# Two-layer graph network: relational messages, gated update, MLP, scatter-added neighbour sums

A Trainium2 kernel in raw Bass, and a series of changes to it. Each change is traced through the code, then its result is given.

The kernel handles 25 tiles of 128 nodes with one program per engine, ordered only by semaphores. In the first phase each tile of `xr` gets statistics on DVE (`stats0`), a scale and bias on Pool (`scale_bias0`), a normalised row on ACT (`norm_row`) and two products on PE, and the sync engine stores the resulting messages to `msg_table`. Seven of those tiles also carry slots, in which PE and DVE turn the edge lists and weights and fill `ctrl`. The messages are then gathered per edge group and added into `aggT`, gates and an MLP update the nodes, and Pool scatter-adds rows into the four `acc` tables. A last pass over pairs of tiles sums these tables and writes `out`.

## The inputs

The reference program's inputs, by name, type and shape:

~~~text
x: float32 [3125, 256]
src: int32 [53125]
dst: int32 [53125]
edge_type_2: int32 [53125]
edge_weight: float32 [53125]
L0_gnn_W_rel: float32 [2, 256, 256]
L0_gnn_b_rel: float32 [2, 256]
L0_gnn_W_ih: float32 [1024, 256]
L0_gnn_b_ih: float32 [1024]
L0_gnn_b_hh: float32 [1024]
L0_gnn_W1: float32 [128, 256]
L0_gnn_b1: float32 [128]
L0_gnn_W2: float32 [128, 128]
L0_gnn_b2: float32 [128]
L0_gnn_W3: float32 [256, 128]
L0_gnn_b3: float32 [256]
L1_gnn_W1: float32 [256, 256]
L1_gnn_b1: float32 [256]
L1_gnn_W2: float32 [256, 256]
L1_gnn_b2: float32 [256]
L1_gnn_eps: float32 [1]
L1_gnn_offset: float32 [256]
L1_gnn_scale: float32 [256]
~~~

## The kernel

This version passes the check below. Parts that the changes do not touch are left out, as marked.

~~~python
from contextlib import ExitStack
import concourse.bass as bass
from concourse import mybir
P = 128
F32 = mybir.dt.float32
I32 = mybir.dt.int32
ALU = mybir.AluOpType
ACT = mybir.ActivationFunctionType
AX = mybir.AxisListType
GROUP = 8
ACCS = 4
LAG = 3
def gnn_kernel(nc, x, src, dst, edge_type_2, edge_weight, W_rel, b_rel, W_ih, b_ih, b_hh, W1, b1, W2, b2,
               W3, b3, G_W1, G_b1, G_W2, G_b2, G_eps, G_offset, G_scale, out):
    NODES, D = x.shape
    EDGES = src.shape[0]
    NT = -(-NODES // P)
    LAST = NODES - (NT - 1) * P
    ET = -(-EDGES // P)
    NG = ET // GROUP
    NPAIR = NG // 2
    ROWS = NT * P + P
    KD = D // P
    assert D == 256 and NG * GROUP == ET and NG % 2 == 0 and ET <= 512 and NPAIR == NT + 1
    assert ROWS == 26 * P and b1.shape[0] == P
    EC = -(-ET // P)
    FULL = (EC - 1) * P
    RT = ET - FULL
    PART = EDGES - (ET - 1) * P
    ZROW = 2 * NODES
    FLAG = NG
    ctx = ExitStack()
    with ctx:
        def sb(name, shape, dt=F32):
            return ctx.enter_context(nc.sbuf_tensor(name, shape, dt))
        def sem(name):
            return ctx.enter_context(nc.semaphore(name))
        msg_table = nc.dram_tensor("msg_table", [2 * NODES + 1, D], F32).ap()
        g_table = nc.dram_tensor("g_table", [ROWS, D], F32).ap()
        acc = [nc.dram_tensor(f"acc{k}", [ROWS, D], F32).ap() for k in range(ACCS)]
# ... lines 41 to 50 left out
        zeros = sb("zeros", [P, D])
        rel_raw = sb("rel_raw", [P, 2, KD, D])
        relT = sb("relT", [P, 2, KD, D])
        ih_raw = sb("ih_raw", [P, 6, D])
# ... lines 55 to 63 left out
        NB = 22
# ... lines 65 to 67 left out
        gate_half = sb("gate_half", [P, 8])
        brel_b = sb("brel_b", [P, 2, D])
        b3_row = sb("b3_row", [1, D])
        b2_row = sb("b2_row", [1, D])
# ... lines 72 to 74 left out
        eps_b = sb("eps_b", [P, 1])
        xr = sb("xr", [P, NT, D])
        aggT = sb("aggT", [P, KD, ROWS])
        e_int = sb("e_int", [P, 3, EC, P], I32)
        e_w = sb("e_w", [P, EC, P])
        e_f = sb("e_f", [P, 3, EC, P])
        srcT = sb("srcT", [P, ET])
        dstT = sb("dstT", [P, ET])
# ... lines 83 to 136 left out
        def pair_of(buffer, slot):
            return buffer.rearrange("p a b -> p (a b)")[:, slot * 2 * D:(slot + 1) * 2 * D].rearrange("p (u d) -> p u d", u=2)
# ... lines 139 to 146 left out
        bank = [ctx.enter_context(nc.psum_tensor(f"bank{i}", [P, 512], F32)) for i in range(8)]
        s_xin = [sem(f"s_xin{i}") for i in range(3)]
        s_edges = sem("s_edges"); s_wrel = sem("s_wrel"); s_bias = sem("s_bias"); s_wts = sem("s_wts")
        s_pad = sem("s_pad"); s_zero = sem("s_zero"); s_zrow = sem("s_zrow"); s_aggz = sem("s_aggz")
        s_const = sem("s_const"); s_const_step = sem("s_const_step")
        s_relps = sem("s_relps"); s_relT = sem("s_relT")
        s_ef = sem("s_ef"); s_eps_ps = sem("s_eps_ps"); s_eT = sem("s_eT")
        s_base_ps = sem("s_base_ps"); s_base = sem("s_base"); s_prep = sem("s_prep")
        s_viol = sem("s_viol"); s_ctrl = sem("s_ctrl"); s_gidx = sem("s_gidx")
# ... lines 156 to 180 left out
        s_sstaged = [sem(f"s_sstaged{b}") for b in range(2)]
        g_staged2 = sem("g_staged2"); g_gathered2 = sem("g_gathered2")
        f_loaded = [sem(f"f_loaded{q}") for q in range(2)]
        l_s23 = sem("l_s23"); l_s01 = sem("l_s01"); l_tot = sem("l_tot"); l_turned = sem("l_turned")
        l_rT = sem("l_rT"); l_prod = sem("l_prod"); l_r = sem("l_r"); l_stats = sem("l_stats")
        l_aggr = sem("l_aggr"); l_veps = sem("l_veps"); l_rstd = sem("l_rstd"); l_mrs = sem("l_mrs")
        l_nbias = sem("l_nbias"); l_n = sem("l_n"); l_q = sem("l_q"); l_out = sem("l_out")
        l_stored = [sem(f"l_stored{q}") for q in range(2)]
        go_aggr = sem("go_aggr"); go_scale = sem("go_scale"); go_gather = sem("go_gather")
        go_windows = sem("go_windows"); go_stage = sem("go_stage")
        block = ctx.enter_context(nc.Block())
        NPT = (NT + 1) // 2
        assert NT == 2 * NPT - 1 and NPT % 2 == 1
        X_LOADS = [(0, 3), (3, 10), (10, NT - 1)]
        LEAD = X_LOADS[0][1]
        MID = 8
        N_CLEARED = 16 * (NT * (ACCS - 1) + ACCS + 2)
        NSLOT = 7
        def flag_of(e):
            e.wait_ge(s_ctrl, 2)
            return e.value_load(ctrl[0:1, FLAG:FLAG + 1], min_val=0, max_val=1)
        @block.sync
        def _(sp):
            def load_x(n):
                a, b = X_LOADS[n]
                sp.dma_start(xr[:, a:b, :], x[a * P:b * P, :].rearrange("(t p) d -> p t d", p=P)).then_inc(s_xin[n], 16)
            load_x(0)
            for r in range(2):
                sp.dma_start(rel_raw[:, r], W_rel[r].rearrange("(c p) i -> p c i", p=P)).then_inc(s_wrel, 16)
            sp.wait_ge(s_bias, 16 * 6)
            load_x(1)
            load_x(2)
            sp.wait_ge(s_pad, 3)
            sp.dma_start(xr[0:LAST, NT - 1, :], x[(NT - 1) * P:NODES, :]).then_inc(s_xin[2], 16)
            for n, a in enumerate((src, dst, edge_type_2, edge_weight)):
                e, c = (e_int[:, n], None) if n < 3 else (e_w, None)
                sp.dma_start(e[:, 0:EC - 1, :], a[0:FULL * P].rearrange("(c p e) -> p c e", p=P, e=P)).then_inc(s_edges, 16)
                sp.dma_start(e[0:RT - 1, EC - 1, :], a[FULL * P:(ET - 1) * P].rearrange("(p e) -> p e", e=P)).then_inc(s_edges, 16)
                sp.dma_start(e[RT - 1:RT, EC - 1, 0:PART], a[(ET - 1) * P:EDGES].unsqueeze(0)).then_inc(s_edges, 16)
                if n < 2:
                    sp.dma_start(e[RT - 1:RT, EC - 1, PART:P], a[EDGES - (P - PART):EDGES].unsqueeze(0)).then_inc(s_edges, 16)
            loads = [(ih_raw[:, 0:2, :], W_ih[0:D, :].rearrange("(c p) i -> p c i", p=P)),
                     (ih_raw[:, 2:6, :], W_ih[2 * D:4 * D, :].rearrange("(c p) i -> p c i", p=P)),
                     (w1_raw[:, :], W1), (w2_raw[:, :], W2),
                     (w3_raw[:, :, :], W3.rearrange("(c p) i -> p c i", p=P)),
                     (gw1[:, :, :], G_W1.rearrange("(k p) o -> p k o", p=P)),
                     (gw2[:, :, :], G_W2.rearrange("(k p) o -> p k o", p=P)),
                     (b3_row[:, :], b3.unsqueeze(0)),
                     (b2_row[:, :], G_b2.unsqueeze(0)),
                     (gb1_b[:, :], G_b1.unsqueeze(0).to_broadcast([P, D])),
                     (scale_b[:, :], G_scale.unsqueeze(0).to_broadcast([P, D])),
                     (offset_b[:, :], G_offset.unsqueeze(0).to_broadcast([P, D])),
                     (eps_b[:, :], G_eps.unsqueeze(0).to_broadcast([P, 1]))]
            assert len(loads) == N_WTS
            sp.dma_start(msg_table[ZROW:ZROW + 1, :], zeros[0:1, :]).then_inc(s_zrow, 16)
            def store_messages(t, rows):
                for r in range(2):
                    sp.wait_ge(s_yrow, t * 2 + (r + 1))
                    sp.dma_start(msg_table[bass.ds(t * P + r * NODES, rows), :],
                                 yrow[0:rows, r, :]).then_inc(s_ystored[r], 16)
            for t in range(4):
                store_messages(t, P)
                for to, of in loads[t::4]:
                    sp.dma_start(to, of).then_inc(s_wts, 16)
            with sp.Fori(4, NT - 1) as t:
                store_messages(t, P)
            sp.wait_ge(s_gidx, 1)
            for b in range(2):
                sp.dma_start(ix[:, b, :], gidx[:, b * GROUP:(b + 1) * GROUP]).then_inc(s_staged[b], 16)
            store_messages(NT - 1, LAST)
            def store_g(w, rows):
                sp.wait_ge(s_grow, w + 1)
                sp.dma_start(g_table[bass.ds(w * P, P), :], grow[:, :]).then_inc(s_gstored, 16)
                sp.wait_ge(s_gsc, w + 1)
                sp.dma_start(acc[0][bass.ds(w * P, rows), :], gsc[0:rows, :]).then_inc(s_acc0, 16)
            def clear_rows(w):
                for k in range(1, ACCS):
                    sp.dma_start(acc[k][bass.ds(w * P, P), :], zeros[:, :]).then_inc(s_zero, 16)
            def clear_spare_rows():
                for to in [acc[k][NT * P:ROWS, :] for k in range(ACCS)] + [g_table[NT * P:ROWS, :]]:
                    sp.dma_start(to, zeros[:, :]).then_inc(s_zero, 16)
                sp.dma_start(acc[0][NODES:NT * P, :], zeros[0:NT * P - NODES, :]).then_inc(s_zero, 16)
            def stage_rows(i, b):
                sp.wait_ge(s_sidx, i * 2 + b + 1)
                sp.sem_inc(go_stage, 1)
                sp.wait_ge(s_passed, i * (2 * GROUP) + (b * GROUP + ACCS))
                sp.sem_inc(go_stage, 1)
                sp.dma_start(sx[:, b, :], sidx[:, bass.ds(i * (2 * GROUP) + b * GROUP, GROUP)]).then_inc(s_sstaged[b], 16)
            flag = flag_of(sp)
            with sp.If(flag < 1):
                def stage(i):
                    for b in range(2):
                        sp.wait_ge(s_gathered[b], i * (16 * GROUP))
                        sp.dma_start(ix[:, b, :], gidx[:, bass.ds(i * (2 * GROUP) + b * GROUP, GROUP)]).then_inc(s_staged[b], 16)
# ... lines 275 to 287 left out
                def load_window(i, b):
                    base = sp.value_load(ctrl[0:1, bass.ds(i * 2 + b, 1)], min_val=0, max_val=NODES - 1)
                    sp.wait_ge(s_comb, i * 4 + (2 * b + 2))
                    sp.dma_start(hwin[:, b, :], g_table[bass.ds(base, P), :]).then_inc(s_hwin[b], 16)
# ... lines 292 to 320 left out
            def load_sums(p, q, n):
                sp.wait_ge(l_tot, p + 1)
                for k in range(ACCS):
                    sp.dma_start(fa[q][:, k, 0:n, :],
                                 acc[k][bass.ds(p * (2 * P), n * P), :].rearrange("(u p) d -> p u d", p=P)).then_inc(f_loaded[q], 16)
            def store_out(p, q):
                sp.wait_ge(l_out, p + 2)
                sp.dma_start(out[bass.ds(p * (2 * P), 2 * P), :].rearrange("(u p) d -> p u d", p=P), f_o[q]).then_inc(l_stored[q], 16)
# ... lines 329 to 347 left out
        def _(pool):
            pool.memset(zeros[:, :], 0.0)
            pool.memset(e_int[0:RT, 2, EC - 1, :], 2).then_inc(s_pad, 1)
            pool.memset(e_w[0:RT, EC - 1, :], 0.0).then_inc(s_pad, 1)
            pool.memset(xr[:, NT - 1, :], 0.0).then_inc(s_pad, 1)
            pool.memset(ident[:, :], 0.0)
            pool.memset(row0[:, :], 0.0)
# ... lines 355 to 360 left out
            pool.iota(wbase[:, :], [[P, NT]], base=0, channel_multiplier=0, allow_small_or_imprecise_dtypes=True)
            pool.iota(spare[:, :], [[1, 1]], base=NODES, channel_multiplier=1,
                      allow_small_or_imprecise_dtypes=True).then_inc(s_const_step, 1)
            pool.wait_ge(s_const_step, 1)
            pool.affine_select(out=ident[:, :], in_=ident[:, :], compare_op=ALU.not_equal, fill=1.0, base=0,
                               pattern=[[-1, P]], channel_multiplier=1)
            pool.affine_select(out=row0[:, :], in_=row0[:, :], compare_op=ALU.not_equal, fill=1.0, base=0,
                               pattern=[[0, P]], channel_multiplier=1)
            pool.affine_select(out=earlier[:, :], in_=earlier[:, :], compare_op=ALU.is_gt, fill=0.0, base=0,
                               pattern=[[-1, P]], channel_multiplier=1).then_inc(s_const, 1)
            def scale_bias0(t):
                col = bass.ds(t, 1)
                pool.wait_ge(s_aggr0, t + 1)
                pool.tensor_tensor(veps0[:, col], mv0[:, col, 1:2].rearrange("p t a -> p (t a)"), ln_eps[:, :], ALU.add).then_inc(s_veps0, 1)
                pool.wait_ge(s_veps0, t + 1)
                pool.tensor_tensor(rstd0[:, col], veps0[:, col], minus_half[:, 0:1], ALU.pow).then_inc(s_rstd0, 1)
                pool.wait_ge(s_rstd0, t + 1)
                pool.tensor_tensor(mrs0[:, col], mv0[:, col, 0:1].rearrange("p t a -> p (t a)"), rstd0[:, col], ALU.mult).then_inc(s_mrs0, 1)
                pool.wait_ge(s_mrs0, t + 1)
                pool.tensor_tensor(nbias0[:, col], mrs0[:, col], minus_one[:, :], ALU.mult).then_inc(s_nbias0, 1)
            with pool.Fori(0, LEAD + 2) as t:
                scale_bias0(t)
            pool.wait_ge(s_edges, 16 * 14)
            for n in range(3):
                pool.tensor_copy(e_f[:, n, 0:EC - 1, :], e_int[:, n, 0:EC - 1, :])
                pool.tensor_copy(e_f[0:RT, n, EC - 1, :], e_int[0:RT, n, EC - 1, :]).then_inc(s_ef, 1)
                scale_bias0(LEAD + 2 + n)
            assert MID == LEAD + 5
            for k in range(KD):
                pool.memset(aggT[:, k, :], 0.0).then_inc(s_aggz, 1)
                scale_bias0(MID + k)
            with pool.Fori(MID + KD, NT) as t:
                scale_bias0(t)
            pool.sem_inc(s_passed, GROUP)
            def gather(table, index, b, signal, j0=0, j1=GROUP):
                for j in range(j0, j1):
                    pool.indirect_dma_start(msgs[:, b, j, :], None, table,
                                            bass.IndirectOffsetOnAxis(ap=ix[:, index, j:j + 1], axis=0)).then_inc(signal, 16)
            def scatter(i, b):
                pool.wait_ge(s_sstaged[b], i * 16 + 16)
                for j in range(GROUP):
                    k = j % ACCS
                    if j % (GROUP // 2) == 0:
                        pool.wait_ge(s_combsb, i * 4 + (2 * b + j // (GROUP // 2) + 3))
                    if k == 0:
                        pool.wait_ge(s_acc0, 16 * NT)
                    pool.wait_ge(s_scattered[k], i * 64 + (32 * b + 16 * (j // ACCS)))
                    pool.sem_inc(s_passed, 1)
                    pool.indirect_dma_start(acc[k], bass.IndirectOffsetOnAxis(ap=sx[:, b, j:j + 1], axis=0),
                                            comb[:, b, j, :], None, compute_op=ALU.add).then_inc(s_scattered[k], 16)
            def scale_bias(n, which):
                pool.wait_ge(s_aggr, n + 1)
                pool.sem_inc(go_scale, 1)
                pool.tensor_scalar(veps[:, which:which + 1], mv[:, which, 1:2], 1e-5, None, ALU.add).then_inc(s_veps, 1)
                pool.wait_ge(s_veps, n + 1)
# ... lines 416 to 459 left out
            pool.nop()
            def sum23(p, q, n):
                pool.wait_ge(f_loaded[q], (p - q) * (8 * ACCS) + 16 * ACCS)
                pool.wait_ge(l_tot, p + 1)
                pool.tensor_tensor(f_s23[q][:, 0:n, :], fa[q][:, 2, 0:n, :], fa[q][:, 3, 0:n, :], ALU.add).then_inc(l_s23, 1)
            def row_scale(p, q, n):
                pool.wait_ge(l_n, p)
                pool.wait_ge(l_aggr, p + 1)
                pool.sem_inc(go_scale, 1)
                mean, var = (mv[:, 0:n, c:c + 1].rearrange("p t a -> p (t a)") for c in range(2))
                pool.tensor_scalar(veps[:, 0:n], var, 1e-10, None, ALU.add).then_inc(l_veps, 1)
                pool.wait_ge(l_veps, p + 1)
                pool.tensor_tensor(rstd[:, 0:n], veps[:, 0:n], minus_half[:, 0:n], ALU.pow).then_inc(l_rstd, 1)
                pool.wait_ge(l_rstd, p + 1)
                pool.tensor_tensor(mrs[:, 0:n], mean, rstd[:, 0:n], ALU.mult).then_inc(l_mrs, 1)
                pool.wait_ge(l_mrs, p + 1)
                pool.sem_inc(go_scale, 1)
                pool.tensor_scalar(nbias[:, 0:n], mrs[:, 0:n], -1.0, None, ALU.mult).then_inc(l_nbias, 1)
            def times_scale(p, q, n):
                pool.wait_ge(l_n, p + 1)
                pool.wait_ge(l_out, p)
                pool.tensor_tensor(f_q[q][:, 0:n, :], f_n[:, 0:n, :], scale_b[:, :].unsqueeze(1).to_broadcast([P, n, D]),
                                   ALU.mult).then_inc(l_q, 1)
            sum23(0, 0, 2)
            sum23(1, 1, 2)
            with pool.Fori(0, NPT // 2 - 1) as i:
                for q in range(2):
                    sum23(i * 2 + (q + 2), q, 2)
                    row_scale(i * 2 + q, q, 2)
                    times_scale(i * 2 + q, q, 2)
            sum23(NPT - 1, 0, 1)
            row_scale(NPT - 3, 0, 2)
            times_scale(NPT - 3, 0, 2)
            row_scale(NPT - 2, 1, 2)
            times_scale(NPT - 2, 1, 2)
            row_scale(NPT - 1, 0, 1)
            times_scale(NPT - 1, 0, 1)
        @block.scalar
        def _(act):
            act.dma_start(bias_rows[0:4, :], b_rel.rearrange("r (k p) -> (r k) p", p=P)).then_inc(s_bias, 16)
            act.dma_start(brel_b[:, :, :], b_rel.unsqueeze(0).to_broadcast([P, 2, D])).then_inc(s_bias, 16)
            act.dma_start(bias_rows[4:12, :], b_ih.rearrange("(k p) -> k p", p=P)).then_inc(s_bias, 16)
            act.dma_start(bias_rows[12:20, :], b_hh.rearrange("(k p) -> k p", p=P)).then_inc(s_bias, 16)
            act.dma_start(bias_rows[20:21, :], b1.unsqueeze(0)).then_inc(s_bias, 16)
            act.dma_start(bias_rows[21:22, :], b2.unsqueeze(0)).then_inc(s_bias, 16)
            def norm_row(t):
                act.wait_ge(s_tr, t)
                act.wait_ge(s_nbias0, t + 1)
                act.activation(hrow[:, :], xr[:, bass.ds(t, 1), :].rearrange("p a d -> p (a d)"), ACT.Relu,
                               bias=nbias0[:, bass.ds(t, 1)], scale=rstd0[:, bass.ds(t, 1)]).then_inc(s_hrow, 1)
            def copy_hT(t):
                act.wait_ge(s_tr, t + 1)
                act.wait_ge(s_a, t * 2)
                act.copy(hT[:, :, :].rearrange("p k n -> p (k n)"), bank[0][:, 0:D]).then_inc(s_hT, 1)
            def mid(t, r):
                act.wait_ge(s_a, t * 2 + (r + 1))
                act.wait_ge(s_b, t * 2)
                for o in range(KD):
                    last = act.activation(midT[:, r, o, :], bank[2 + r][:, o * P:(o + 1) * P], ACT.Relu,
                                          bias=bias[:, 2 * r + o:2 * r + o + 1])
                last.then_inc(s_mid, 1)
            def messages(t, r):
                act.wait_ge(s_ysum, t * 2 + (r + 1))
                act.wait_ge(s_ystored[r], t * 16)
                act.activation(yrow[:, r, :], ysum[:, r, :], ACT.Relu).then_inc(s_yrow, 1)
            norm_row(0)
            copy_hT(0)
            act.wait_ge(s_relT, 3)
            def table_tile(t, before, more):
                if more:
                    norm_row(t + 1)
                if before is not None:
                    messages(before, 1)
                mid(t, 0)
                mid(t, 1)
                if more:
                    copy_hT(t + 1)
                messages(t, 0)
# ... lines 538 to 557 left out
            def mlp1(w):
                act.wait_ge(s_w1, w + 1)
                act.wait_ge(s_w2, w)
                act.activation(x1T[:, :], bank[4][:, 0:P], ACT.Relu, bias=bias[:, 20:21], scale=0.5).then_inc(s_x1, 1)
            def mlp2(w):
                act.wait_ge(s_w2, w + 1)
                act.wait_ge(s_w3, w)
                act.activation(x2T[:, :], bank[4][:, P:2 * P], ACT.Relu, bias=bias[:, 21:22]).then_inc(s_x2, 1)
            def norm_row1(w):
                act.wait_ge(s_tr1, w)
                act.wait_ge(s_nbias, w + 1)
                act.activation(hrow[:, :], xr[:, bass.ds(w, 1), :].rearrange("p a d -> p (a d)"), ACT.Relu,
                               bias=nbias[:, 1:2], scale=rstd[:, 1:2]).then_inc(s_hrow1, 1)
            def copy_hT1(w):
                act.wait_ge(s_tr1, w + 1)
                act.wait_ge(s_g, w)
                act.copy(hT[:, :, :].rearrange("p k n -> p (k n)"), bank[6][:, 0:D]).then_inc(s_hT1, 1)
            def g_rows(w):
                act.wait_ge(s_gsc, w + 1)
                act.wait_ge(s_gstored, w * 16)
                act.copy(grow[:, :], bank[7][:, 0:D]).then_inc(s_grow, 1)
# ... lines 579 to 633 left out
            def relu_rows(p, q, n):
                act.wait_ge(l_prod, p + 3)
                act.wait_ge(l_aggr, p)
                act.activation(f_r[q][:, 0:n, :].rearrange("p u d -> p (u d)"), bank[2 + q][:, 0:n * D], ACT.Relu).then_inc(l_r, 1)
# ... lines 638 to 658 left out
        def _(dve):
            def stats(v, n, which, applied, count, summed=None):
                dve.wait_ge(s_xin[0], 16)
                dve.wait_ge(applied, count)
                if summed is not None:
# ... lines 664 to 668 left out
            def x_tile(t):
                return xr[:, bass.ds(t, 1), :].rearrange("p a d -> p (a d)")
            def stats0(t):
                dve.wait_ge(s_aggr0, t)
# ... lines 673 to 678 left out
                dve.tensor_copy(mv0[:, bass.ds(t, 1), :].rearrange("p a s -> p (a s)"), mv_of[:, :]).then_inc(s_aggr0, 1)
            dve.wait_ge(s_xin[0], 16)
            dve.sem_inc(go_aggr, 1)
            for t in range(LEAD):
                stats0(t)
            dve.wait_ge(s_relps, 1)
# ... lines 685 to 693 left out
            def edge_columns():
                for n, to in enumerate((srcT, dstT, typT)):
                    dve.wait_ge(s_eps_ps, n + 1)
                    dve.tensor_copy(to[:, :], bank[(6, 7, 1)[n]][:, 0:ET]).then_inc(s_eT, 1)
                yield
                dve.wait_ge(s_eps_ps, 4)
                dve.tensor_copy(wT[:, :], bank[6][:, 0:ET]).then_inc(s_eT, 1)
                prep = [0]
                def step(ins):
                    prep[0] += 1
                    ins.then_inc(s_prep, 1)
                    dve.wait_ge(s_prep, prep[0])
                dve.wait_ge(s_eT, 4)
                for r in range(2):
                    step(dve.tensor_scalar(isr[:, r, :], typT[:, :], float(r), None, ALU.is_equal))
                    step(dve.scalar_tensor_tensor(out=isr[:, r, :], in0=srcT[:, :], scalar=float(r * NODES - ZROW),
                                                  in1=isr[:, r, :], op0=ALU.add, op1=ALU.mult))
                yield
                step(dve.scalar_tensor_tensor(out=gidx[:, :], in0=isr[:, 0, :], scalar=float(ZROW), in1=isr[:, 1, :],
                                              op0=ALU.add, op1=ALU.add))
                step(dve.tensor_copy(dst_i[:, :], dstT[:, :]))
                step(dve.tensor_scalar(to_spare[:, :], srcT[:, :], -1.0, spare[:, 0:1], ALU.mult, ALU.add))
                dve.tensor_scalar(onep[:, :], eps_b[:, :], 1.0, None, ALU.add).then_inc(s_gidx, 1)
                yield
                dve.wait_ge(s_base_ps, 1)
                dve.tensor_copy(base_f[:, :], bank[7][:, 0:NG]).then_inc(s_base, 1)
                evacuate(0, 2)
                yield
                dve.wait_ge(s_base, 1)
                step(dve.tensor_tensor(loc[:, :, :], dstT[:, :].rearrange("p (g j) -> p g j", j=GROUP),
                                       base_f[:, :].unsqueeze(2).to_broadcast([P, NG, GROUP]), ALU.subtract))
                step(dve.tensor_reduce(chk[:, 0:1], loc[:, :, :].rearrange("p g j -> p (g j)"), AX.X, ALU.max))
                step(dve.tensor_reduce(chk[:, 1:2], loc[:, :, :].rearrange("p g j -> p (g j)"), AX.X, ALU.min))
                step(dve.tensor_scalar(chk[:, 2:3], chk[:, 0:1], float(P - 1), None, ALU.is_gt))
                step(dve.scalar_tensor_tensor(out=chk[:, 3:4], in0=chk[:, 1:2], scalar=0.0, in1=chk[:, 2:3],
                                              op0=ALU.is_lt, op1=ALU.add))
                evacuate(2, 5)
                yield
                step(dve.tensor_tensor(chk_row[:, 0, 0:NG - 1], base_f[0:1, 1:NG], base_f[0:1, 0:NG - 1], ALU.is_lt))
                step(dve.tensor_reduce(chk_row[:, 1, 0:1], chk_row[:, 0, 0:NG - 1], AX.X, ALU.max))
                nw = NPAIR - LAG
                step(dve.scalar_tensor_tensor(out=chk_row[:, 2, 0:nw], in0=wbase[0:1, 0:nw], scalar=float(P),
                                              in1=base_f[0:1, 2 * LAG:NG:2], op0=ALU.add, op1=ALU.is_gt))
                step(dve.tensor_reduce(chk_row[:, 1, 1:2], chk_row[:, 2, 0:nw], AX.X, ALU.max))
                dve.tensor_copy(ctrl[0:1, 0:NG], base_f[0:1, :])
                step(dve.tensor_tensor(chk_row[:, 1, 2:3], chk_row[:, 1, 0:1], chk_row[:, 1, 1:2], ALU.add))
                step(dve.tensor_tensor(chk[0:1, 3:4], chk[0:1, 3:4], chk_row[:, 1, 2:3], ALU.add))
                dve.sem_inc(s_viol, 1)
                evacuate(5, 6)
                yield
                dve.wait_ge(s_viol, 2)
                step(dve.tensor_scalar(ctrl[0:1, FLAG:FLAG + 1], bank[6][0:1, 0:1], 0.0, None, ALU.is_gt))
                dve.sem_inc(s_ctrl, 2)
                yield
            def evacuate(a, b):
                of = [(w3T[:, :], bank[6][:, 0:D]), (w1T[:, :, :].rearrange("p k o -> p (k o)"), bank[1][:, 0:D]),
                      (w2T[:, :], bank[1][:, D:D + P])] + \
                     [(ihT[:, 2 * c:2 * c + 2].rearrange("p c k o -> p (c k o)"), bank[(6, 7, 6)[c]][:, :]) for c in range(3)]
                for n in range(a, b):
                    dve.wait_ge(s_wps, n + 1)
                    dve.tensor_copy(*of[n]).then_inc(s_wT, 1)
            def add_bias(t, r):
                dve.wait_ge(s_b, t * 2 + (r + 1))
                dve.wait_ge(s_yrow, t * 2)
                dve.tensor_tensor(ysum[:, r, :], bank[4 + r][:, 0:D], brel_b[:, r, :], ALU.add).then_inc(s_ysum, 1)
            def table_tile(t, ahead=True):
                if ahead:
                    stats0(t + LEAD)
                add_bias(t, 0)
                add_bias(t, 1)
            dve.wait_ge(s_bias, 16 * 6)
            dve.wait_ge(s_xin[1], 16)
            dve.sem_inc(go_aggr, 1)
            with dve.Fori(0, X_LOADS[1][1] - LEAD) as t:
                table_tile(t)
            dve.wait_ge(s_xin[2], 32)
            dve.sem_inc(go_aggr, 1)
            with dve.Fori(X_LOADS[1][1] - LEAD, MID) as t:
                table_tile(t)
            slots = edge_columns()
            for n in range(NSLOT):
                next(slots)
                table_tile(MID + n)
            with dve.Fori(MID + NSLOT, NT - LEAD) as t:
                table_tile(t)
            with dve.Fori(NT - LEAD, NT) as t:
                table_tile(t, False)
            dve.sem_inc(s_added, 2)
            dve.wait_ge(s_aggz, KD)
            def one_hot(i, b):
                dve.wait_ge(s_summed, i * 2 + (b + 1))
                dve.tensor_tensor(oh[:, b, :, :], iota_row[:, :].unsqueeze(1).to_broadcast([P, GROUP, P]),
                                  loc[:, bass.ds(i * 2 + b, 1), :].rearrange("p a j -> p (a j)").unsqueeze(2).to_broadcast([P, GROUP, P]),
                                  ALU.is_equal).then_inc(s_oh, 1)
            def add_window(i, b):
                base = dve.value_load(ctrl[0:1, bass.ds(i * 2 + b, 1)], min_val=0, max_val=NODES - 1)
                dve.wait_ge(s_summed, i * 2 + (b + 3))
                dve.wait_ge(s_added, i * 2 + (b + 2))
                v = aggT[:, :, bass.ds(base, P)]
                dve.tensor_tensor(v, v, bank[b][:, 0:D].rearrange("p (k n) -> p k n", k=KD), ALU.add).then_inc(s_added, 1)
            def cell_c(w):
                dve.wait_ge(s_tg, w + 1)
                dve.wait_ge(s_tcell, w)
                dve.scalar_tensor_tensor(out=cell[:, :, :], in0=tg[:, 0:2, :], scalar=1.0, in1=tg[:, 2:4, :],
                                         op0=ALU.add, op1=ALU.mult).then_inc(s_cell, 1)
            def cell_h(w):
                dve.wait_ge(s_tcell, w + 1)
                dve.wait_ge(s_w1, w)
                dve.scalar_tensor_tensor(out=hn[:, :, :], in0=tg[:, 4:6, :], scalar=1.0, in1=tcell[:, :, :],
                                         op0=ALU.add, op1=ALU.mult).then_inc(s_hn, 1)
            def residual(w):
                dve.wait_ge(s_w3, w + 1)
                dve.tensor_tensor(x_tile(w), x_tile(w), bank[5][:, 0:D], ALU.add).then_inc(s_xr, 1)
                stats(x_tile(w), w, 1, s_hrow1, w, w + 1)
# ... lines 808 to 814 left out
            def sources(i, b, done):
                dve.wait_ge(s_sidx, done)
                dve.tensor_copy(scol[:, b, :], srcT[:, bass.ds(i * (2 * GROUP) + b * GROUP, GROUP)]).then_inc(s_scol, 1)
            def same_source(i, b, used):
# ... lines 819 to 821 left out
                for c in range(2):
                    last = dve.tensor_tensor(same[:, b, 4 * c:4 * c + 4, :], bank[c][:, :].rearrange("p (j e) -> p j e", e=P),
                                             scol[:, b, 4 * c:4 * c + 4].unsqueeze(2).to_broadcast([P, 4, P]), ALU.is_equal)
                last.then_inc(s_same, 1)
            def scatter_rows(i, b):
                dve.wait_ge(s_same, i * 2 + (b + 1))
                dve.wait_ge(s_dup, i * 2 + b)
                dve.tensor_tensor(prior[:, :, :], same[:, b], earlier[:, :].unsqueeze(1).to_broadcast([P, GROUP, P]),
                                  ALU.mult).then_inc(s_prior, 1)
                dve.wait_ge(s_prior, i * 2 + (b + 1))
# ... lines 832 to 839 left out
            def weigh(i, b, what, sem_in, used):
                dve.wait_ge(sem_in, i * 2 + (b + 1))
                dve.wait_ge(*used(i, b))
                wcol = wT[:, bass.ds(i * (2 * GROUP) + b * GROUP, GROUP)].unsqueeze(2).to_broadcast([P, GROUP, P])
                dve.tensor_tensor(ohw[:, b], what, wcol, ALU.mult).then_inc(s_ohw, 1)
            dve.wait_ge(s_wT, 6)
            flag = flag_of(dve)
            with dve.If(flag < 1):
# ... lines 848 to 879 left out
                def group_round(i, b, more):
                    if more:
                        sources(*((i, 1) if b == 0 else (i + 1, 0)), i * 2 + b)
                    dve.wait_ge(*used(i, b))
                    dve.tensor_tensor(ohw[:, b], iota_row[:, :].unsqueeze(1).to_broadcast([P, GROUP, P]),
                                      loc[:, bass.ds(i * 2 + b, 1), :].rearrange("p a j -> p (a j)").unsqueeze(2).to_broadcast([P, GROUP, P]),
                                      ALU.is_equal).then_inc(s_eq, 1)
                    same_source(i, b, used)
# ... lines 888 to 894 left out
            with dve.Else():
                with dve.Fori(0, NG) as g:
                    with dve.Fori(0, NT) as w:
                        k = g * NT + w
                        dve.wait_ge(g_oh, k)
                        dve.tensor_tensor(wloc[:, :], dstT[:, bass.ds(g * GROUP, GROUP)],
                                          wbase[:, bass.ds(w, 1)].to_broadcast([P, GROUP]), ALU.subtract).then_inc(g_loc, 1)
                        dve.wait_ge(g_loc, k + 1)
                        dve.wait_ge(g_summed, k)
                        dve.tensor_tensor(oh[:, 0, :, :], iota_row[:, :].unsqueeze(1).to_broadcast([P, GROUP, P]),
                                          wloc[:, :].unsqueeze(2).to_broadcast([P, GROUP, P]), ALU.is_equal).then_inc(g_oh, 1)
                        dve.wait_ge(g_summed, k + 1)
                        dve.wait_ge(g_added, k)
                        v = aggT[:, :, bass.ds(w * P, P)]
                        dve.tensor_tensor(v, v, bank[0][:, 0:D].rearrange("p (k n) -> p k n", k=KD), ALU.add).then_inc(g_added, 1)
                with dve.Fori(0, NT) as w:
# ... lines 911 to 943 left out
            def add_rows(p, q, n):
                dve.wait_ge(l_q, p + 1)
                dve.wait_ge(l_stored[q], (p - q) * 8)
                dve.tensor_tensor(f_o[q][:, 0:n, :], f_q[q][:, 0:n, :], xr[:, bass.ds(p * 2, n), :], ALU.add).then_inc(l_out, 1)
            def pair_round(p, q, n, before, after):
                if after:
# ... lines 950 to 967 left out
        def _(pe):
            pe.wait_ge(s_const, 1)
            pe.wait_ge(s_wrel, 32)
            for r in range(2):
                for k in range(KD):
                    for c in range(KD):
                        last = pe.transpose(bank[4 + r][:, k * D + c * P:k * D + (c + 1) * P],
                                            rel_raw[:, r, c, k * P:(k + 1) * P], ident[:, :])
                last.then_inc(s_relps, 1)
            pe.wait_ge(s_bias, 16 * 6)
            pe.transpose(bank[6][:, 0:NB], bias_rows[:, :], ident[0:NB, 0:NB]).then_inc(s_relps, 1)
            def turn(t):
# ... lines 980 to 988 left out
                    for k in range(KD):
                        last = pe.matmul(bank[2 + r][:, o * P:(o + 1) * P], relT[:, r, k, o * P:(o + 1) * P],
                                         hT[:, k, :], start=(k == 0), stop=(k == KD - 1))
                last.then_inc(s_a, 1)
            def product2(t, r):
                pe.wait_ge(s_mid, t * 2 + (r + 1))
                pe.wait_ge(s_ysum, t * 2)
                for k in range(KD):
                    last = pe.matmul(bank[4 + r][:, 0:D], midT[:, r, k, :], relT[:, r, k, :], start=(k == 0), stop=(k == KD - 1))
                last.then_inc(s_b, 1)
            def edge_columns(n):
                a = e_f[:, n] if n < 3 else e_w
                for c in range(EC):
                    rows = P if c < EC - 1 else RT
                    last = pe.transpose(bank[(6, 7, 1, 6)[n]][:, c * P:c * P + rows], a[0:rows, c, :], ident[0:rows, 0:rows])
                last.then_inc(s_eps_ps, 1)
            def gate_weights(n):
                for c in range(2):
                    for k in range(KD):
                        last = pe.transpose(bank[(6, 7, 6)[n]][:, (2 * c + k) * P:(2 * c + k + 1) * P],
                                            ih_raw[:, 2 * n + c, k * P:(k + 1) * P], ident[:, :])
                last.then_inc(s_wps, 1)
            def layout():
                pe.wait_ge(s_ef, 3)
                for n in range(3):
                    edge_columns(n)
                yield
                pe.wait_ge(s_eT, 1)
                edge_columns(3)
                yield
                pe.wait_ge(s_eT, 2)
                pe.matmul(bank[7][:, 0:NG], row0[:, :], dstT[:, 0:ET:GROUP], start=True, stop=True).then_inc(s_base_ps, 1)
                yield
                pe.wait_ge(s_wts, 16 * N_WTS)
                pe.wait_ge(s_eT, 4)
                for c in range(KD):
                    last = pe.transpose(bank[6][:, c * P:(c + 1) * P], w3_raw[:, c, :], ident[:, :])
                last.then_inc(s_wps, 1)
                for k in range(KD):
                    last = pe.transpose(bank[1][:, k * P:(k + 1) * P], w1_raw[:, k * P:(k + 1) * P], ident[:, :])
                last.then_inc(s_wps, 1)
                yield
                pe.wait_ge(s_wT, 2)
                pe.transpose(bank[1][:, D:D + P], w2_raw[:, :], ident[:, :]).then_inc(s_wps, 1)
                gate_weights(0)
                pe.wait_ge(s_base, 1)
                gate_weights(1)
                yield
                pe.wait_ge(s_wT, 4)
                gate_weights(2)
                yield
                pe.wait_ge(s_viol, 1)
                pe.wait_ge(s_wT, 6)
                pe.matmul(bank[6][0:1, 0:1], chk[:, 3:4], ones[:, 0:1], start=True, stop=True).then_inc(s_viol, 1)
                yield
            turn(0)
            pe.wait_ge(s_relT, 3)
            def table_tile(t, last):
                product1(t, 0)
                product1(t, 1)
                if not last:
                    turn(t + 1)
                product2(t, 0)
                product2(t, 1)
            with pe.Fori(0, MID) as t:
                table_tile(t, False)
            slots = layout()
            for n in range(NSLOT):
                next(slots)
                table_tile(MID + n, False)
            with pe.Fori(MID + NSLOT, NT - 1) as t:
                table_tile(t, False)
            table_tile(NT - 1, True)
# ... lines 1062 to 1071 left out
            def ready(i, b):
                pe.wait_ge(s_oh, i * 2 + (b + 1))
                pe.wait_ge(s_gathered[b], i * (16 * GROUP) + 16 * GROUP)
                pe.wait_ge(s_added, i * 2 + (b + 1))
            def gates(w):
                pe.wait_ge(s_tg, w)
                for c in range(6):
                    for k in range(KD):
                        last = pe.matmul(bank[2 + c // 4][:, (c % 4) * P:(c % 4 + 1) * P], ihT[:, c, k, :],
                                         aggT[:, k, bass.ds(w * P, P)], start=(k == 0), stop=(k == KD - 1))
                last.then_inc(s_gates, 1)
            def mlp1(w):
# ... lines 1084 to 1088 left out
            def mlp2(w):
                pe.wait_ge(s_x1, w + 1)
                pe.wait_ge(s_x2, w)
                pe.matmul(bank[4][:, P:2 * P], w2T[:, :], x1T[:, :], start=True, stop=True).then_inc(s_w2, 1)
# ... lines 1093 to 1119 left out
            def source_rows(i, b):
                pe.wait_ge(s_scol, i * 2 + (b + 1))
                pe.wait_ge(s_same, i * 2 + b)
                for j in range(GROUP):
                    last = pe.transpose(bank[j // 4][:, (j % 4) * P:(j % 4 + 1) * P],
                                        scol[:, b, j:j + 1].to_broadcast([P, P]), ident[:, :])
                last.then_inc(s_srow, 1)
            def rows_out(i, b, lhs, rhs):
# ... lines 1128 to 1135 left out
                def both(i):
                    for b in range(2):
                        ready(i, b)
                        sum_window(b, (half0, half1), s_summed)
# ... lines 1140 to 1173 left out
                def window_rows(i, b):
                    pe.wait_ge(s_mcopied, i * 2 + (b + 1))
                    pe.wait_ge(s_hwin[b], i * 16 + 16)
                    rows_out(i, b, lambda j: m_sb[:, b, j, :], lambda j: hwin[:, b, :])
# ... lines 1178 to 1240 left out
N_WTS = 13
_INS = ['x', 'src', 'dst', 'edge_type_2', 'edge_weight', 'L0_gnn_W_rel', 'L0_gnn_b_rel', 'L0_gnn_W_ih', 'L0_gnn_b_ih',
        'L0_gnn_b_hh', 'L0_gnn_W1', 'L0_gnn_b1', 'L0_gnn_W2', 'L0_gnn_b2', 'L0_gnn_W3', 'L0_gnn_b3', 'L1_gnn_W1',
        'L1_gnn_b1', 'L1_gnn_W2', 'L1_gnn_b2', 'L1_gnn_eps', 'L1_gnn_offset', 'L1_gnn_scale']
def kernel(**inputs):
# ... lines 1246 to 1251 left out
    for name in _INS:
        a = _np.ascontiguousarray(inputs[name])
        arrays[f"in_{name}_dram"] = a
        args.append(nc.dram_tensor(f"in_{name}_dram", a.shape, _mybir.dt.from_np(a.dtype), kind="ExternalInput").ap())
    shape = inputs['x'].shape
    args.append(nc.dram_tensor("out_0_dram", shape, _mybir.dt.float32, kind="ExternalOutput").ap())
# ... lines 1258 to 1261 left out
~~~

## The check

Each version is built for the chip and then run in the instruction-level simulator with its race detector on. The run must end, and the outputs must be finite and agree with the reference within bounds. A version can fail by a data race (a PSUM bank conflict among them), a semaphore race, a deadlock, NaN or inf, wrong values, a read of memory that it has not written, or a refusal by the build. The simulator fills memory that was never written with NaN and refuses most reads of bytes that still belong to an earlier tile.

## Change 1, to the kernel above

~~~diff
--- before.py
+++ after.py
@@ -201,15 +201,11 @@
             return e.value_load(ctrl[0:1, FLAG:FLAG + 1], min_val=0, max_val=1)
         @block.sync
         def _(sp):
-            def load_x(n):
-                a, b = X_LOADS[n]
-                sp.dma_start(xr[:, a:b, :], x[a * P:b * P, :].rearrange("(t p) d -> p t d", p=P)).then_inc(s_xin[n], 16)
-            load_x(0)
-            for r in range(2):
-                sp.dma_start(rel_raw[:, r], W_rel[r].rearrange("(c p) i -> p c i", p=P)).then_inc(s_wrel, 16)
-            sp.wait_ge(s_bias, 16 * 6)
-            load_x(1)
-            load_x(2)
+            for i, (a, b) in enumerate(X_LOADS):
+                sp.dma_start(xr[:, a:b, :], x[a * P:b * P, :].rearrange("(t p) d -> p t d", p=P)).then_inc(s_xin[i], 16)
+                if i == 0:
+                    for r in range(2):
+                        sp.dma_start(rel_raw[:, r], W_rel[r].rearrange("(c p) i -> p c i", p=P)).then_inc(s_wrel, 16)
             sp.wait_ge(s_pad, 3)
             sp.dma_start(xr[0:LAST, NT - 1, :], x[(NT - 1) * P:NODES, :]).then_inc(s_xin[2], 16)
             for n, a in enumerate((src, dst, edge_type_2, edge_weight)):
~~~

The change replaces `load_x` with a loop over `X_LOADS` and removes the sync engine's `sp.wait_ge(s_bias, 16 * 6)`, keeping the order in which the `xr` and `rel_raw` loads are issued. Two things are to be checked: whether every reader of `bias_rows` and `brel_b` has its own wait on `s_bias`, and whether each `s_xin` wait still covers the tiles of `xr` read after it.

Six DMAs on the scalar queue fill `bias_rows` and `brel_b`, each adding 16 to `s_bias`, 96 in all. PE transposes `bias_rows` right after its own `pe.wait_ge(s_bias, 16 * 6)`. DVE reads `brel_b` in `add_bias`, first called after `dve.wait_ge(s_bias, 16 * 6)`. The sync loads behind the removed wait touch neither buffer, so both readers stay ordered.

`NT` is 25, so `X_LOADS` covers tiles 0 to 2, 3 to 9 and 10 to 23, and load `i` still raises `s_xin[i]`. DVE runs `stats0` on tiles 0 to 2 after `s_xin[0]` at 16, and on tiles 3 to 9 after `s_xin[1]` at 16. Tiles 10 to 24 follow `dve.wait_ge(s_xin[2], 32)`, which takes the third load and the load of tile 24; that one stays behind `sp.wait_ge(s_pad, 3)` and hence behind its memset. ACT reads a tile in `norm_row(t)` only behind `s_nbias0`, which Pool raises after DVE's `s_aggr0` for the same tile. Every read of `xr` is covered.

Verdict: it passes the check.

Result: the version passed the check.

## Change 2, to the kernel above

~~~diff
--- before.py
+++ after.py
@@ -231,6 +231,8 @@
                      (scale_b[:, :], G_scale.unsqueeze(0).to_broadcast([P, D])),
                      (offset_b[:, :], G_offset.unsqueeze(0).to_broadcast([P, D])),
                      (eps_b[:, :], G_eps.unsqueeze(0).to_broadcast([P, 1]))]
+            for to, of in loads:
+                sp.dma_start(to, of).then_inc(s_wts, 16)
             assert len(loads) == N_WTS
             sp.dma_start(msg_table[ZROW:ZROW + 1, :], zeros[0:1, :]).then_inc(s_zrow, 16)
             def store_messages(t, rows):
@@ -238,11 +240,7 @@
                     sp.wait_ge(s_yrow, t * 2 + (r + 1))
                     sp.dma_start(msg_table[bass.ds(t * P + r * NODES, rows), :],
                                  yrow[0:rows, r, :]).then_inc(s_ystored[r], 16)
-            for t in range(4):
-                store_messages(t, P)
-                for to, of in loads[t::4]:
-                    sp.dma_start(to, of).then_inc(s_wts, 16)
-            with sp.Fori(4, NT - 1) as t:
+            with sp.Fori(0, NT - 1) as t:
                 store_messages(t, P)
             sp.wait_ge(s_gidx, 1)
             for b in range(2):
@@ -779,7 +777,7 @@
             with dve.Fori(NT - LEAD, NT) as t:
                 table_tile(t, False)
             dve.sem_inc(s_added, 2)
-            dve.wait_ge(s_aggz, KD)
+            dve.wait_ge(s_aggz, 1)
             def one_hot(i, b):
                 dve.wait_ge(s_summed, i * 2 + (b + 1))
                 dve.tensor_tensor(oh[:, b, :, :], iota_row[:, :].unsqueeze(1).to_broadcast([P, GROUP, P]),
@@ -1009,7 +1007,7 @@
                                             ih_raw[:, 2 * n + c, k * P:(k + 1) * P], ident[:, :])
                 last.then_inc(s_wps, 1)
             def layout():
-                pe.wait_ge(s_ef, 3)
+                pe.wait_ge(s_ef, 1)
                 for n in range(3):
                     edge_columns(n)
                 yield
~~~

The change issues all of `loads` before the message stores, runs those stores in one `Fori`, and lowers the waits on `s_aggz` and `s_ef` to 1. Two things are to be checked: whether `s_ef` at 1 means that all three planes of `e_f` are written before `edge_columns` reads them, and whether `s_aggz` at 1 means that all of `aggT` is zeroed before `add_window` adds to it.

Pool copies plane `n` of `e_f` and then calls `scale_bias0(LEAD + 2 + n)`, so plane 2 stands ahead of tile 7, and one `s_ef` increment alone vouches for plane 0. PE enters `layout()` after its trips 0 to 7, the last of which waits in `product2` for `s_mid` at 16. ACT's `table_tile` runs `norm_row(t + 1)` ahead of `mid(t, 0)`, so before `mid(7, 1)` it had waited in `norm_row(7)` for `s_nbias0` at 8. Pool makes that increment at the end of `scale_bias0(7)`. The Trainium skill's GPSIMD Engine Reference says that a core starts an instruction after its share of the previous one, and that completion needs all eight cores. All three planes are therefore written.

`KD` is 2, and the two `aggT` memsets precede `scale_bias0(8)` and `scale_bias0(9)`. DVE's tile 24 waits in `add_bias` for `s_b` at 50, hence for `mid(24, 1)`, `norm_row(24)` and the twenty-fifth `s_nbias0`. Both halves are zero before `add_window`. Each load is issued once, 13 × 16 = 208.

Verdict: it passes the check.

Result: the version passed the check.

## Change 3, on top of change 1

~~~diff
--- before.py
+++ after.py
@@ -227,6 +227,8 @@
                      (scale_b[:, :], G_scale.unsqueeze(0).to_broadcast([P, D])),
                      (offset_b[:, :], G_offset.unsqueeze(0).to_broadcast([P, D])),
                      (eps_b[:, :], G_eps.unsqueeze(0).to_broadcast([P, 1]))]
+            for to, of in loads:
+                sp.dma_start(to, of).then_inc(s_wts, 16)
             assert len(loads) == N_WTS
             sp.dma_start(msg_table[ZROW:ZROW + 1, :], zeros[0:1, :]).then_inc(s_zrow, 16)
             def store_messages(t, rows):
@@ -234,11 +236,7 @@
                     sp.wait_ge(s_yrow, t * 2 + (r + 1))
                     sp.dma_start(msg_table[bass.ds(t * P + r * NODES, rows), :],
                                  yrow[0:rows, r, :]).then_inc(s_ystored[r], 16)
-            for t in range(4):
-                store_messages(t, P)
-                for to, of in loads[t::4]:
-                    sp.dma_start(to, of).then_inc(s_wts, 16)
-            with sp.Fori(4, NT - 1) as t:
+            with sp.Fori(0, NT - 1) as t:
                 store_messages(t, P)
             sp.wait_ge(s_gidx, 1)
             for b in range(2):
@@ -377,15 +375,12 @@
             with pool.Fori(0, LEAD + 2) as t:
                 scale_bias0(t)
             pool.wait_ge(s_edges, 16 * 14)
-            for n in range(3):
-                pool.tensor_copy(e_f[:, n, 0:EC - 1, :], e_int[:, n, 0:EC - 1, :])
-                pool.tensor_copy(e_f[0:RT, n, EC - 1, :], e_int[0:RT, n, EC - 1, :]).then_inc(s_ef, 1)
-                scale_bias0(LEAD + 2 + n)
-            assert MID == LEAD + 5
-            for k in range(KD):
-                pool.memset(aggT[:, k, :], 0.0).then_inc(s_aggz, 1)
-                scale_bias0(MID + k)
-            with pool.Fori(MID + KD, NT) as t:
+            pool.tensor_copy(e_f[:, :, 0:EC - 1, :], e_int[:, :, 0:EC - 1, :])
+            pool.tensor_copy(e_f[0:RT, :, EC - 1, :], e_int[0:RT, :, EC - 1, :]).then_inc(s_ef, 1)
+            with pool.Fori(LEAD + 2, MID) as t:
+                scale_bias0(t)
+            pool.memset(aggT[:, :, :], 0.0).then_inc(s_aggz, 1)
+            with pool.Fori(MID, NT) as t:
                 scale_bias0(t)
             pool.sem_inc(s_passed, GROUP)
             def gather(table, index, b, signal, j0=0, j1=GROUP):
@@ -493,11 +488,11 @@
         @block.scalar
         def _(act):
             act.dma_start(bias_rows[0:4, :], b_rel.rearrange("r (k p) -> (r k) p", p=P)).then_inc(s_bias, 16)
-            act.dma_start(brel_b[:, :, :], b_rel.unsqueeze(0).to_broadcast([P, 2, D])).then_inc(s_bias, 16)
             act.dma_start(bias_rows[4:12, :], b_ih.rearrange("(k p) -> k p", p=P)).then_inc(s_bias, 16)
             act.dma_start(bias_rows[12:20, :], b_hh.rearrange("(k p) -> k p", p=P)).then_inc(s_bias, 16)
             act.dma_start(bias_rows[20:21, :], b1.unsqueeze(0)).then_inc(s_bias, 16)
             act.dma_start(bias_rows[21:22, :], b2.unsqueeze(0)).then_inc(s_bias, 16)
+            act.dma_start(brel_b[:, :, :], b_rel.unsqueeze(0).to_broadcast([P, 2, D])).then_inc(s_bias, 16)
             def norm_row(t):
                 act.wait_ge(s_tr, t)
                 act.wait_ge(s_nbias0, t + 1)
@@ -775,7 +770,7 @@
             with dve.Fori(NT - LEAD, NT) as t:
                 table_tile(t, False)
             dve.sem_inc(s_added, 2)
-            dve.wait_ge(s_aggz, KD)
+            dve.wait_ge(s_aggz, 1)
             def one_hot(i, b):
                 dve.wait_ge(s_summed, i * 2 + (b + 1))
                 dve.tensor_tensor(oh[:, b, :, :], iota_row[:, :].unsqueeze(1).to_broadcast([P, GROUP, P]),
@@ -1005,7 +1000,7 @@
                                             ih_raw[:, 2 * n + c, k * P:(k + 1) * P], ident[:, :])
                 last.then_inc(s_wps, 1)
             def layout():
-                pe.wait_ge(s_ef, 3)
+                pe.wait_ge(s_ef, 1)
                 for n in range(3):
                     edge_columns(n)
                 yield
~~~

The change issues `loads` before the message stores, merges the `e_f` copies and the `aggT` memsets with one increment each, lowers their waits to 1, and issues the `brel_b` load last. Two things are to be checked: whether `s_ef` and `s_aggz` at 1 mean that all of `e_f` and `aggT` is written, and whether `scale_bias0` runs once per tile, in order, without a circular wait.

Pool fills `e_f` with two copies: all three planes of chunks 0 to 2, then rows `0:RT` of chunk 3 in all three. `ET` is 416, so `EC` is 4 and `RT` is 32, which is what `edge_columns` transposes. The `s_ef` increment sits on the second copy. By the Trainium skill's GPSIMD Engine Reference an instruction completes when all eight cores have answered, and each core comes to it after its share of the one before, so 1 covers both copies. One `memset` zeroes `aggT[:, :, :]`, and its completion is the increment that DVE awaits.

The three `Fori` loops run `scale_bias0` on tiles 0 to 4, 5 to 7 and 8 to 24, each once, so the `t + 1` counts match. Tile 5 stands behind `s_edges` at 224, whose 14 loads wait only for `s_pad`, raised at Pool's start. `stats0(t)` for `t` ≥ 4 follows `add_bias` of tile `t - 4`, for which ACT has normalised rows up to `t - 3`. Each step depends on earlier rows only, and no circle forms.

Verdict: it passes the check.

Result: the version passed the check.

## Change 4, on top of change 3

~~~diff
--- before.py
+++ after.py
@@ -201,11 +201,15 @@
             return e.value_load(ctrl[0:1, FLAG:FLAG + 1], min_val=0, max_val=1)
         @block.sync
         def _(sp):
-            for i, (a, b) in enumerate(X_LOADS):
-                sp.dma_start(xr[:, a:b, :], x[a * P:b * P, :].rearrange("(t p) d -> p t d", p=P)).then_inc(s_xin[i], 16)
-                if i == 0:
-                    for r in range(2):
-                        sp.dma_start(rel_raw[:, r], W_rel[r].rearrange("(c p) i -> p c i", p=P)).then_inc(s_wrel, 16)
+            def load_x(n):
+                a, b = X_LOADS[n]
+                sp.dma_start(xr[:, a:b, :], x[a * P:b * P, :].rearrange("(t p) d -> p t d", p=P)).then_inc(s_xin[n], 16)
+            load_x(0)
+            for r in range(2):
+                sp.dma_start(rel_raw[:, r], W_rel[r].rearrange("(c p) i -> p c i", p=P)).then_inc(s_wrel, 16)
+            sp.wait_ge(s_bias, 16 * 6)
+            load_x(1)
+            load_x(2)
             sp.wait_ge(s_pad, 3)
             sp.dma_start(xr[0:LAST, NT - 1, :], x[(NT - 1) * P:NODES, :]).then_inc(s_xin[2], 16)
             for n, a in enumerate((src, dst, edge_type_2, edge_weight)):
@@ -488,11 +492,11 @@
         @block.scalar
         def _(act):
             act.dma_start(bias_rows[0:4, :], b_rel.rearrange("r (k p) -> (r k) p", p=P)).then_inc(s_bias, 16)
+            act.dma_start(brel_b[:, :, :], b_rel.unsqueeze(0).to_broadcast([P, 2, D])).then_inc(s_bias, 16)
             act.dma_start(bias_rows[4:12, :], b_ih.rearrange("(k p) -> k p", p=P)).then_inc(s_bias, 16)
             act.dma_start(bias_rows[12:20, :], b_hh.rearrange("(k p) -> k p", p=P)).then_inc(s_bias, 16)
             act.dma_start(bias_rows[20:21, :], b1.unsqueeze(0)).then_inc(s_bias, 16)
             act.dma_start(bias_rows[21:22, :], b2.unsqueeze(0)).then_inc(s_bias, 16)
-            act.dma_start(brel_b[:, :, :], b_rel.unsqueeze(0).to_broadcast([P, 2, D])).then_inc(s_bias, 16)
             def norm_row(t):
                 act.wait_ge(s_tr, t)
                 act.wait_ge(s_nbias0, t + 1)
~~~

The change restores `load_x` with a wait for `s_bias` at `16 * 6` before the second and third loads of `xr`, and moves the `brel_b` load to second place on the scalar queue. Two things are to be checked: whether `s_bias` reaches `16 * 6` without anything that the sync engine issues later, and whether the `s_xin` waits still cover every tile of `xr` that is read.

The scalar block opens with six `dma_start` lines and no wait in front of them: `bias_rows` in five pieces and `brel_b` once. Each reads a kernel input and adds 16, so `s_bias` ends at exactly 96. The sync engine's `sp.wait_ge(s_bias, 16 * 6)` asks for all six, whatever order they land in, and none of them needs a sync instruction. PE and DVE ask for the same full count before they read `bias_rows` and `brel_b`, so the place of the `brel_b` load in the queue is free.

`load_x(0)` and both `rel_raw` loads are issued ahead of the wait, so `s_xin[0]` and `s_wrel` do not hang on it. `load_x(1)` writes tiles 3 to 9, and DVE reads those after `s_xin[1]` at 16. `load_x(2)` writes tiles 10 to 23 and the later partial load writes tile 24; both raise `s_xin[2]`, and DVE waits for 32 before `stats0(10)`. ACT reads each tile behind `s_nbias0`, which follows DVE's `s_aggr0` for that tile. Every tile of `xr` is covered.

Verdict: it passes the check.

Result: the version passed the check.

## Change 5, on top of change 3

~~~diff
--- before.py
+++ after.py
@@ -475,12 +475,12 @@
             sum23(1, 1, 2)
             with pool.Fori(0, NPT // 2 - 1) as i:
                 for q in range(2):
-                    sum23(i * 2 + (q + 2), q, 2)
                     row_scale(i * 2 + q, q, 2)
                     times_scale(i * 2 + q, q, 2)
-            sum23(NPT - 1, 0, 1)
+                    sum23(i * 2 + (q + 2), q, 2)
             row_scale(NPT - 3, 0, 2)
             times_scale(NPT - 3, 0, 2)
+            sum23(NPT - 1, 0, 1)
             row_scale(NPT - 2, 1, 2)
             times_scale(NPT - 2, 1, 2)
             row_scale(NPT - 1, 0, 1)
@@ -488,6 +488,7 @@
         @block.scalar
         def _(act):
             act.dma_start(bias_rows[0:4, :], b_rel.rearrange("r (k p) -> (r k) p", p=P)).then_inc(s_bias, 16)
+            act.dma_start(brel_b[:, :, :], b_rel.unsqueeze(0).to_broadcast([P, 2, D])).then_inc(s_bias, 16)
             act.dma_start(bias_rows[4:12, :], b_ih.rearrange("(k p) -> k p", p=P)).then_inc(s_bias, 16)
             act.dma_start(bias_rows[12:20, :], b_hh.rearrange("(k p) -> k p", p=P)).then_inc(s_bias, 16)
             act.dma_start(bias_rows[20:21, :], b1.unsqueeze(0)).then_inc(s_bias, 16)
~~~

The change moves each later `sum23` call behind a `row_scale` and `times_scale` pair, and adds a `brel_b` load in second place on the scalar queue beside the one already issued last. Two things are to be checked: whether `s_bias` at `16 * 6` means that `bias_rows` and `brel_b` are completely written, and whether `l_aggr` can reach the count `row_scale` awaits before the following `sum23` runs.

Seven DMAs on the scalar queue now raise `s_bias`: `bias_rows` in five pieces and `brel_b` twice, 112 in all. PE and DVE still wait for `16 * 6`, which is 96, and that count can be reached with a load such as `bias_rows[21:22, :]` still in flight. The two `brel_b` loads stand second and seventh, and the scalar block waits for nothing between them. The Trainium skill's page DMA: Bandwidth & Descriptors says that a later DMA on one queue may finish its write before an earlier one. Both write the whole of `brel_b`, so these writes race. They are met ahead of the short count, since both are issued at the head of the scalar program. Their bytes are equal, so on a chip the pair alone does no harm; the short count can.

`sum23(2, 0, 2)` now follows `row_scale(0, 0, 2)` and its wait for `l_aggr` at 1, and each pair is still summed once. These calls stand at the tail of Pool's program, long after the race on `brel_b` has decided.

Verdict: it fails with a data race.

Result: the version failed with a data race.

~~~text
RaceCondition: Single-core race (core 0)
WRITE(brel_b) without proper synchronization with prior op WRITE(brel_b) that updates s_bias to 32, but this WRITE only waited on s_bias >= 0. Both are SDMA packets (numbered per (queue, engine) ring, over the whole run, in the order their producers registered them): prior is packets on HWDGE queue of Activation (qActDynamicHW) engines 0,1,2,3,4,5,6,7,8,9,10,11,12,13,14,15 (#1 on engine 0); current is packets on HWDGE queue of Activation (qActDynamicHW) engines 0,1,2,3,4,5,6,7,8,9,10,11,12,13,14,15 (#6 on engine 0): same ring (engine 0), but no packet from #1 up to (not including) #6 carries D [cut]
[cut]
~~~

## Change 6, on top of change 3

~~~diff
--- before.py
+++ after.py
@@ -201,11 +201,15 @@
             return e.value_load(ctrl[0:1, FLAG:FLAG + 1], min_val=0, max_val=1)
         @block.sync
         def _(sp):
-            for i, (a, b) in enumerate(X_LOADS):
-                sp.dma_start(xr[:, a:b, :], x[a * P:b * P, :].rearrange("(t p) d -> p t d", p=P)).then_inc(s_xin[i], 16)
-                if i == 0:
-                    for r in range(2):
-                        sp.dma_start(rel_raw[:, r], W_rel[r].rearrange("(c p) i -> p c i", p=P)).then_inc(s_wrel, 16)
+            def load_x(n):
+                a, b = X_LOADS[n]
+                sp.dma_start(xr[:, a:b, :], x[a * P:b * P, :].rearrange("(t p) d -> p t d", p=P)).then_inc(s_xin[n], 16)
+            load_x(0)
+            for r in range(2):
+                sp.dma_start(rel_raw[:, r], W_rel[r].rearrange("(c p) i -> p c i", p=P)).then_inc(s_wrel, 16)
+            sp.wait_ge(s_bias, 16 * 6)
+            load_x(1)
+            load_x(2)
             sp.wait_ge(s_pad, 3)
             sp.dma_start(xr[0:LAST, NT - 1, :], x[(NT - 1) * P:NODES, :]).then_inc(s_xin[2], 16)
             for n, a in enumerate((src, dst, edge_type_2, edge_weight)):
@@ -227,8 +231,6 @@
                      (scale_b[:, :], G_scale.unsqueeze(0).to_broadcast([P, D])),
                      (offset_b[:, :], G_offset.unsqueeze(0).to_broadcast([P, D])),
                      (eps_b[:, :], G_eps.unsqueeze(0).to_broadcast([P, 1]))]
-            for to, of in loads:
-                sp.dma_start(to, of).then_inc(s_wts, 16)
             assert len(loads) == N_WTS
             sp.dma_start(msg_table[ZROW:ZROW + 1, :], zeros[0:1, :]).then_inc(s_zrow, 16)
             def store_messages(t, rows):
@@ -488,11 +490,11 @@
         @block.scalar
         def _(act):
             act.dma_start(bias_rows[0:4, :], b_rel.rearrange("r (k p) -> (r k) p", p=P)).then_inc(s_bias, 16)
+            act.dma_start(brel_b[:, :, :], b_rel.unsqueeze(0).to_broadcast([P, 2, D])).then_inc(s_bias, 16)
             act.dma_start(bias_rows[4:12, :], b_ih.rearrange("(k p) -> k p", p=P)).then_inc(s_bias, 16)
             act.dma_start(bias_rows[12:20, :], b_hh.rearrange("(k p) -> k p", p=P)).then_inc(s_bias, 16)
             act.dma_start(bias_rows[20:21, :], b1.unsqueeze(0)).then_inc(s_bias, 16)
             act.dma_start(bias_rows[21:22, :], b2.unsqueeze(0)).then_inc(s_bias, 16)
-            act.dma_start(brel_b[:, :, :], b_rel.unsqueeze(0).to_broadcast([P, 2, D])).then_inc(s_bias, 16)
             def norm_row(t):
                 act.wait_ge(s_tr, t)
                 act.wait_ge(s_nbias0, t + 1)
~~~

The change restores `load_x` with a wait for `s_bias` at `16 * 6`, removes the loop that issues the DMAs in `loads`, and moves the `brel_b` load to second place on the scalar queue. Two things are to be checked: whether `s_bias` reaches `16 * 6` without anything the sync engine issues later, and whether `s_wts` reaches `16 * N_WTS` with every buffer in `loads` written.

Six loads at the head of the scalar block, with no wait in front, raise `s_bias` to 96. `sp.wait_ge(s_bias, 16 * 6)` needs nothing that the sync engine issues later, so this place holds.

`loads` is still built and `assert len(loads) == N_WTS` still counts 13 entries. In the version it starts from, the removed loop issued them, and the `Fori` behind it stores only `yrow`. `s_wts` thus stays at 0 through those stores, and `eps_b` is unwritten. DVE reads `eps_b` in its third slot, ahead of tile 10, in `dve.tensor_scalar(onep[:, :], eps_b[:, :], 1.0, None, ALU.add)`, with no wait on `s_wts` in that slot. That instruction raises `s_gidx`, and the sync engine stops at `sp.wait_ge(s_gidx, 1)` after the stores, so nothing it issues later can fill `eps_b` in time.

A second fault is PE's wait for `s_wts` at 208 in its fourth slot, ahead of tile 11. DVE's third slot needs PE only through tile 9 and its second slot, so the read of unwritten `eps_b` comes before that wait can stall everything.

Verdict: it reads memory that it has not written, or goes out of bounds.

Result: the version read memory that it had not written, or went out of bounds.

~~~text
RuntimeError: Attempt to read data for sbuf tensor eps_b (id: 39) accessed memory that's uninitialized
~~~
